# A change to a kernel

A Trainium2 kernel in raw Bass. Each change is traced through the code before it is run; then its result is given, and at the end why.

## The inputs

From the reference program:

~~~python
kernel_name = 'mk_xattn_ffn_d2_seqx_r4_0787e5'
~~~

The reference program's inputs, by name, type and shape:

~~~text
x: float32 [2, 1024, 256]
ctx_1024: float32 [2, 77, 256]
L0_xattn_Wq: float32 [256, 16, 64]
L0_xattn_Wk: float32 [256, 16, 64]
L0_xattn_Wv: float32 [256, 16, 64]
L0_xattn_scale_q: float32 [64]
L0_xattn_scale_k: float32 [64]
L0_xattn_Wo: float32 [16, 64, 256]
L0_xattn_bo: float32 [256]
L0_ffn_router_w: float32 [256, 8]
L0_ffn_w_in: float32 [8, 256, 256]
L0_ffn_b_in: float32 [8, 256]
L0_ffn_w_out: float32 [8, 256, 256]
L0_ffn_b_out: float32 [8, 256]
L1_xattn_W: float32 [256, 512]
L1_xattn_b: float32 [256]
L1_ffn_router_w: float32 [8, 256]
L1_ffn_router_b: float32 [8]
L1_ffn_w1: float32 [8, 1024, 256]
L1_ffn_b1: float32 [8, 1024]
L1_ffn_w2: float32 [8, 256, 1024]
L1_ffn_b2: float32 [8, 256]
~~~

## The kernel

This version passes the check below. Parts that the changes do not touch are left out, as marked.

~~~python
import math
from contextlib import ExitStack
import concourse.bass as bass
from concourse import mybir
F32, F16, I32, U32 = mybir.dt.float32, mybir.dt.float16, mybir.dt.int32, mybir.dt.uint32
ALU = mybir.AluOpType
ACT = mybir.ActivationFunctionType
AX = mybir.AxisListType
P = 128
RSQRT_SEED = 0x5F3759DF
def product(shape):
    r = 1
# ... lines 13 to 15 left out
def carve(region, at, shape, dt):
    size = 2 if dt == F16 else 4
    end = at + product(shape) * size
    v = region[:, at // 4:(end + 3) // 4]
    if dt != F32:
        v = v.bitcast(dt)
    if len(shape) > 1:
        names = [f"d{n}" for n in range(len(shape))]
        v = v.rearrange(f"p ({' '.join(names)}) -> p {' '.join(names)}", **dict(zip(names[1:], shape[1:])))
    return v, end
class LayerNorm:
    def __init__(self, n, sem, region, at, ps, D, tiles):
        self.n, self.ps = n, ps
        self.full32, at = carve(region, at, [2, D], F32)
        self.rows, at = carve(region, at, [2, 2 * D], F16)
        self.xT, at = carve(region, at, [2, 2 * D // P, P], F16)
# ... lines 32 to 35 left out
        self.before = n // 2 * tiles
# ... lines 37 to 42 left out
def slots_of_tiles(rows, experts, tiles):
    return (rows + experts * (tiles * P - 1)) // (tiles * P)
def build(nc, x, ctx_t, wq, wk, wv, scale_q, scale_k, wo, bo, rw0, w_in0, b_in0, w_out0, b_out0,
          cw1_t, cw2_t, cb, rw1_t, rb1, w1_t, b1, w2_t, b2, out):
    T, D = x.shape
    DC = D // P
# ... lines 49 to 51 left out
    DH = scale_q.shape[0]
# ... lines 53 to 58 left out
    E = rw0.shape[1]
    H0, H1 = b_in0.shape[1] * P // E, b1.shape[1] * P // E
    TILES = (1, 1)
    NSLOTS = [slots_of_tiles(2 * T, E, a) for a in TILES]
    NQS = [a * n for a, n in zip(TILES, NSLOTS)]
# ... lines 64 to 71 left out
    with ExitStack() as ctx:
# ... lines 73 to 75 left out
        def sem(name):
            if name not in sems:
                sems[name] = ctx.enter_context(nc.semaphore(name))
            return sems[name]
# ... lines 80 to 83 left out
        SLR = sb("slot_region", [P, 4096], F32)
# ... lines 85 to 87 left out
        wb_in, at = carve(WBR, 0, [E * 2 * DC * H0], F16)
        wb_out, at = carve(WBR, at, [E * 2 * (H0 // P) * D], F16)
# ... lines 90 to 93 left out
        zt, at = carve(W1R, 0, [NP, NB, 2 * P + PW], F32)
        pb2, at = carve(W1R, at, [KC * P], F32)
# ... lines 96 to 99 left out
        ctx_s, at = carve(W1R, ln1.end, [DC, NB * L], F32)
        cw2, at = carve(W1R, at, [DC, D], F32)
        cmb, at = carve(W1R, at, [DC, NB, P], F32)
        cmean, at = carve(W1R, at, [DC, NB], F32)
        cb_s, at = carve(W1R, at, [NB, D], F32)
        route0, _ = carve(W1R, ln1.end, [1700], F32)
        assert at <= 65536
        wk_s, at = carve(WBR, 0, [DC, HE], F32)
        wv_s, at = carve(WBR, at, [DC, HE], F32)
        wo_s, at = carve(WBR, at, [NP, D], F32)
        assert at <= 32768
        wq_h, at = carve(W2R, 0, [DC, HE], F16)
        wq_l, at = carve(W2R, at, [DC, HE], F16)
        kbh, at = carve(W2R, at, [NP, NB, 2, L], F16)
        kbl, at = carve(W2R, at, [NP, NB, 2, L], F16)
        vw, at = carve(W2R, at, [NB, KC, 2, D], F16)
        qsq, at = carve(W2R, at, [NP, P], F32)
        pb01, at = carve(W2R, at, [2, KC * P], F32)
        qh, at = carve(W2R, at, [NP, P], F16)
        ql, at = carve(W2R, at, [NP, P], F16)
        pth_at = at
        pth, at = carve(W2R, at, [KC, P], F16)
        ptl, at = carve(W2R, at, [KC, P], F16)
        bo_row, at = carve(W2R, at, [D], F32)
        ident_f, at = carve(W2R, at, [P], F32)
        head_sum, at = carve(W2R, at, [NP, NH], F32)
# ... lines 126 to 132 left out
        before = sb("before", [P, P], F32)
# ... lines 134 to 158 left out
        ROW1 = 2 * D + 4
        rows_dram = [nc.dram_tensor("normed_rows", [T, 2 * D], F16).ap(),
                     nc.dram_tensor("gated_rows", [T, ROW1 // 2], U32).ap()]
# ... lines 162 to 179 left out
            v = store.rearrange("p (e s n) -> p e s n", s=2, n=per)
            for e in range(E):
                for part in range(per // CH):
                    c = slice(part * CH, (part + 1) * CH)
                    big.append((e, (src[e, :, c], v[:, e, 0, c], v[:, e, 1, c])))
        A_CH = 16
        EARLY = 4
        own = A_CH - (B_CH - PRE)
        n = len(big) // 2
        big = big[:own] + big[n:n + EARLY] + big[own:n] + big[n + EARLY:]
        chunks += [c for e, c in big if e < E - 1] + [c for e, c in big if e == E - 1]
        NCH = len(chunks)
        LATE = 2 * (per // CH)
        WITH_SLOTS = range(PRE + A_CH, NCH - LATE)
        def by_pool(k):
            return 0 < k < WITH_SLOTS.start and k % 2 == 0
        def scaled(k):
            return sum(by_pool(n) for n in range(k + 1))
        spare, _ = carve(W2R, (E - 2) * 2 * CH * 4, [2, CH], F32)
        RINGED = range(PRE + A_CH + 2, NCH - LATE - 2)
        RIDES = {(4 if k < RINGED.stop else 6) + 2 * n: k for n, k in enumerate(WITH_SLOTS[EARLY:])}
        def raw(k):
            return spare[:, k % 2, :] if k in RINGED and k % 4 >= 2 else STG[:, k % 2, :]
        def staged(k):
            hi = chunks[k][1]
            v = raw(k)[:, 0:product(hi.shape[1:])]
            if len(hi.shape) == 3:
                v = v.rearrange("p (a b) -> p a b", a=hi.shape[1])
            return v
        moes = []
        for layer, (H, wa, wb, b_s) in enumerate(((H0, wb_in, wb_out, b_in0_s), (H1, w1s, w2s, b1_s))):
            m = Moe()
# ... lines 212 to 220 stand in the diff
                m.hh, at = carve(W1R, at, [2, m.HC, m.SW], F16)
                m.hl, at = carve(W1R, at, [2, m.HC, m.SW], F16)
                w_first, at = carve(W1R, at, [2, 2 * DC * H0], F16)
                assert at <= 65536
                m.b2, _ = carve(W2R, 65536 - 8192, [E * D], F32)
            else:
                m.hh, at = carve(WBR, 0, [2, m.HC, m.SW], F16)
                m.hl, at = carve(WBR, at, [2, m.HC, m.SW], F16)
                m.g, at = carve(WBR, at, [2, m.HC, m.SW], F32)
                assert at <= 24576
                m.b2, _ = carve(WBR, 24576, [E * D], F32)
            moes.append(m)
        w_slot = STG[:, :, :].rearrange("p a b -> p (a b)").bitcast(F16).rearrange("p (s n) -> p s n", n=H1)
        NG_BUF = 3
        yg, at = carve(WBR, 0, [NG_BUF, 2, D], F32)
        ln2 = LayerNorm(2, sem, WBR, at, half(0, 0), D, NT)
        ln3 = LayerNorm(3, sem, WBR, ln2.end, half(1, 0), D, NT)
        onehot1, at = carve(SLR, 0, [NT, P, 2], F16)
        route1, at = carve(SLR, at, [1700], F32)
        second, at = carve(SLR, at, [NQS[1]], F32)
        slot_gates, at = carve(SLR, at, [NQS[1]], F32)
        assert ln3.end <= 24576 and at <= 16384
        token_gates = gates[:, :, :].rearrange("p c t -> p (c t)").rearrange("p (t c) -> p t c", c=2)
        behind = route1[:, 1040:1040 + NQS[1]]
        routes = [route0, route1]
        onehots = [onehot0, onehot1]
        GP = 4
        groups = [(a, min(a + GP, KC)) for a in range(0, KC, GP)]
        NG = len(groups)
        score_banks = PSUM[:, 3:6, 0:6 * L].rearrange("p b (h k) -> p b h k", k=L)
        SSQ = bank[5][:, 320:320 + NH]
        LOG = [bank[5][:, 400:400 + E]] * 2
        LOG1 = [bank[4][:, 400:400 + E], bank[5][:, 400:400 + E]]
        q_ps = PSUM[:, 1:3, :].rearrange("p b (j t) -> p (b j) t", t=P)
        o_ps = bank[0][:, 0:D]
        kq_ps = bank[0][0:NH, 0:NB * L]
        trios = [range(j, min(j + 3, NP)) for j in range(0, NP, 3)]
        def trio_ps(home, j):
            return home[j // 3][:, j % 3 * PW:(j % 3 + 1) * PW]
        k_home, v_home = (bank[3], bank[4], bank[5]), (bank[1], bank[2], bank[6])
        def vw_pair(n):
            return bank[6 + n // 2 % 2].rearrange("p (a d) -> p a d", d=D)
        def vw_batch(k):
            return range(VW_STEP * k, VW_STEP * (k + 1)) if 0 <= k < VW_STEPS else ()
        c_ps = [bank[6][:, 0:D], bank[7][:, 0:D]]
        FULL = NP // 3
        LAST = slice(FULL * 6, NH)
        def slot_columns(m, j):
            return bank[7 * (j % 2)].bitcast(F16)[:, 0:2 * DC * m.SW].rearrange("p (c t) -> p c t", t=m.SW)
        def slot_banks(m, j):
            b = 5 if m.A == 2 else 5 + j % 2
            return PSUM[:, b:b + m.A, 0:D]
        def hidden(m, j):
            b = 1 + 2 * (j % 2)
            return PSUM[:, b:b + 2, :].rearrange("p b (c t) -> p (b c) t", t=m.SW)[:, 0:m.HC, :]
        def made(layer, n):
            return layer * NSLOTS[0] + n
        def up_done(layer, n):
            return (sem("half_up"), 2 * n) if layer else (sem("slot_h"), n)
        def gathered(layer, j):
            k = j % moes[layer].RING
            first = TILES[0] * len(range(k, NSLOTS[0], moes[0].RING)) if layer and k < moes[0].RING else 0
            return sem(f"rows_gathered{k}"), 16 * (first + TILES[layer] * (j // moes[layer].RING + 1))
        pairs = rv[:, 0:2, :, :].rearrange("p n b k -> p (n b k)")
        rows2_rstd, rows2_off = pairs[:, 0:4], pairs[:, 4:8]
        pairs = mv[:, 0:2, :, :].rearrange("p n b k -> p (n b k)")
        rows2_mv = pairs.rearrange("p (b o k) -> p b o k", b=2, o=2)
        rows2_var = rv[:, 2, :, :].rearrange("p b k -> p (b k)")
        block = ctx.enter_context(nc.Block())
        @block.sync
        def _(sp):
            def load(dst, src, name):
                sp.dma_start(dst, src).then_inc(sem(name), 16)
            def stage(k):
                if k in RINGED:
                    if k < RINGED.start + 2:
                        sp.wait_ge(sem("attn_done"), NT)
                    else:
                        sp.wait_ge(sem(f"chunk_lo{k % 2}"), k // 2 - 1)
                elif k >= 2:
                    sp.wait_ge(sem(f"chunk_lo{k % 2}"), k // 2)
                    if k == RINGED.stop:
                        sp.wait_ge(sem(f"chunk_lo{1 - k % 2}"), k // 2 - 1)
                loaded = sem(f"chunk_loaded{k % 4}")
                src = chunks[k][0]
                if src is None:
                    n = DC * E
                    for layer, w in enumerate((rw0, rw1_t)):
                        sp.dma_start(STG[:, k % 2, layer * n:(layer + 1) * n].rearrange("p (c e) -> p c e", c=DC),
                                     w.rearrange("(c p) e -> p c e", p=P)).then_inc(
                            loaded if layer else sem("router_loaded"), 16)
                    return
                dst = raw(k)[:, 0:product(src.shape[1:])]
                if len(src.shape) == 3:
                    dst = dst.rearrange("p (a b) -> p a b", a=src.shape[1])
                sp.dma_start(dst, src).then_inc(loaded, 16)
# ... lines 317 to 328 left out
            sp.wait_ge(sem("bo_zeroed"), 1)
# ... lines 330 to 340 left out
            sp.wait_ge(sem("vw_done"), NB * KC)
            rows_v = [r.rearrange("(t p) d -> t p d", p=P) for r in rows_dram]
            def keep_rows(o, i):
                sp.wait_ge(o.lo, i + 1)
                kept = rows_v[0][i] if o.n == 1 else rows_v[1][i, :, 0:D].bitcast(F16)
                sp.dma_start(kept, o.rows[:, i % 2, :]).then_inc(sem(f"rows_kept{o.n}_{i % 2}"), 16)
            stage(PRE)
            stage(PRE + 1)
            for i in range(NT):
                keep_rows(ln1, i)
                stage(PRE + 2 + i)
            yv = y_dram.rearrange("(j a p) d -> j p a d", a=TILES[0], p=P)
            def keep_y(j):
                sp.wait_ge(sem("y_ready"), j + 1)
                sp.dma_start(yv[j], moes[0].y[:, j % moes[0].YB]).then_inc(sem(f"y_kept0_{j % moes[0].YB}"), 16)
            for k in RINGED[0:2]:
                stage(k)
            load(moes[0].b2, b_out0.partition_broadcast(P), "b2_loaded0")
            for j in range(NSLOTS[0] + 4):
                if j + 4 in RIDES:
                    if j < 8:
                        sp.wait_ge(sem("slot_tr"), j + 1)
                    stage(RIDES[j + 4])
                elif j in (NSLOTS[0] - 3, NSLOTS[0] - 1):
                    stage(NCH - LATE + (j > NSLOTS[0] - 3))
                if j >= 4:
                    keep_y(j - 4)
            for k in range(NCH - LATE + 2, NCH):
                stage(k)
            for i in range(NT):
                keep_rows(ln3, i)
                if i == 0:
                    load(moes[1].b2, b2.partition_broadcast(P), "b2_loaded1")
            ov = out[1:T + 1, :].rearrange("(t p) d -> p t d", p=P)
            sp.wait_ge(sem("linear_added"), NT)
            for t in (slice(0, NT // 2), slice(NT // 2, NT)):
                sp.dma_start(ov[:, t, :], X[:, t, :]).then_inc(sem("residual_out"), 16)
# ... lines 378 to 383 stand in the diff
            g = nc.gpsimd
            chain = [0]
            def link(ins):
                chain[0] += 1
                ins.then_inc(sem("pool_chain"), 1)
                pool.wait_ge(sem("pool_chain"), chain[0])
            link(g.memset(neghalf[:, :], -0.5))
            flat = head_sum.rearrange("p j h -> p (j h)")
            link(g.memset(flat, 0.0))
            link(g.memset(flat[0:DH, 0:NP * NH:NH + 2], 1.0))
            g.memset(flat[DH:P, 1:NP * NH:NH + 2], 1.0).then_inc(sem("heads_ready"), 1)
            pool.wait_ge(sem("heads_ready"), 1)
            g.memset(zt, 0.0).then_inc(sem("zt_zeroed"), 1)
            spread = pb2[0:NH, 0:NP * P]
            link(g.memset(spread, 1.0))
            link(g.affine_select(out=spread, in_=spread, compare_op=ALU.is_ge, fill=0.0, base=0,
                                 pattern=[[1, NP * P]], channel_multiplier=-DH))
            g.affine_select(out=spread, in_=spread, compare_op=ALU.is_ge, fill=0.0, base=DH - 1,
                            pattern=[[-1, NP * P]], channel_multiplier=DH).then_inc(sem("spread_ready"), 1)
            for t in (ident_h[:, :], ident_f):
                link(g.memset(t, 0.0))
                link(g.affine_select(out=t, in_=t, compare_op=ALU.not_equal, fill=1.0, base=0,
                                     pattern=[[-1, P]], channel_multiplier=1))
            g.memset(bo_row, 0.0).then_inc(sem("bo_zeroed"), 1)
            link(g.memset(pb01[:, :, NS:KC * P], 0.0))
            link(g.memset(pb2[:, NS:KC * P], 0.0))
            g.memset(pb2[:, NS:NS + 1], PS)
            g.memset(pb01[:, :, NS:NS + 1], PS)
            link(g.memset(ones[:, :], 1.0))
            link(g.affine_select(out=before[:, :], in_=ones[:, :], compare_op=ALU.is_gt, fill=0.0, base=0,
                                 pattern=[[1, P]], channel_multiplier=-1))
            link(g.iota(first8[:, :], pattern=[[-1, E]], base=E, channel_multiplier=0,
# ... lines 416 to 433 left out
                pool.wait_ge(sem("variances"), n + 1)
                at = 2 * (n % 2)
                g.tensor_tensor(rows2_rstd[:, at:at + 2], rows2_var[:, at:at + 2], neghalf[:, 0:1].to_broadcast([P, 2]),
                                ALU.pow).then_inc(sem("powers"), 1)
            def q_rms(i):
                pool.wait_ge(sem("q_ms"), i + 1)
                v = rq[:, i % 2, :]
                link(g.tensor_tensor(v, v, neghalf[:, 0:1].to_broadcast([P, NH]), ALU.pow))
            def p_rows(i):
                return pb[i % 3][:, 0:NS].rearrange("p (h k) -> p h k", k=L)
            def scale_scores(i):
                pool.wait_ge(sem("scores_shifted"), i + 1)
                g.tensor_tensor(p_rows(i), p_rows(i), rq[:, i % 2, :, None].to_broadcast([P, NH, L]),
                                ALU.mult).then_inc(sem("scores_scaled"), 1)
            def norm_weights(i):
                pool.wait_ge(sem("row_sums"), i + 1)
                g.tensor_tensor(p_rows(i), p_rows(i), rs[:, :, None].to_broadcast([P, NH, L]),
                                ALU.mult).then_inc(sem("weights_ready"), 1)
            for s in range(NT + 9):
                if 0 <= s - 3 < NT:
                    q_rms(s - 3)
                    scale_scores(s - 3)
                if s < NT:
                    rstd(ln0, s)
                if 0 <= s - 6 < NT:
                    rstd(ln1, s - 6)
                if 0 < s < PRE and s % 2 == 0:
                    split_lo(s)
                if 0 <= s - 4 < NT:
                    norm_weights(s - 4)
                if 0 <= s - 6 < NT and (PRE + s - 6) % 2 == 0:
                    split_lo(PRE + s - 6)
# ... lines 466 to 473 stand in the diff
                        in_=rows_dram[layer],
                        in_offset=bass.IndirectOffsetOnAxis(ap=index[:, q:q + 1], axis=0)).then_inc(
                        gathered(layer, j)[0], 16)
            def slot_rows(layer):
                pool.wait_ge(sem("routed"), layer + 1)
                for b in range(2):
                    pool.wait_ge(sem(f"rows_kept{1 + 2 * layer}_{b}"), 16 * (NT // 2))
                m = moes[layer]
                if layer == 1:
                    pool.wait_ge(sem("gates_kept"), 16)
                for j in range(m.AHEAD):
                    gather_rows(layer, j)
                if layer == 1:
                    pool.wait_ge(sem("back_ready"), 1)
                for j in range(m.NSLOT + 3 * layer):
                    if j + m.AHEAD < m.NSLOT:
                        gather_rows(layer, j + m.AHEAD)
                    if layer == 1 and j >= 3:
                        scatter_y(j - 3)
                if layer == 0:
                    for b in range(m.YB):
                        pool.wait_ge(sem(f"y_kept0_{b}"), 16 * len(range(b, m.NSLOT, m.YB)))
            def gather_y(layer, i, ring):
                n = ring.shape[1]
                for c in range(2):
                    if i >= n:
                        pool.wait_ge(sem(f"y_used{layer}"), 2 * (i - n) + c + 1)
                    g.indirect_dma_start(
                        out=ring[:, i % n, c, :], out_offset=None, in_=y_dram,
                        in_offset=bass.IndirectOffsetOnAxis(ap=slots[:, i, c:c + 1], axis=0)).then_inc(
                        sem(f"y_gathered{layer}_{i % n}"), 16)
            def scatter_y(j):
                m = moes[1]
# ... lines 507 to 511 left out
                g.indirect_dma_start(
                    out=out, out_offset=bass.IndirectOffsetOnAxis(ap=back[:, j:j + 1], axis=0),
                    in_=m.y[:, j % m.YB, 0, :], in_offset=None, compute_op=ALU.add).then_inc(sem("y_scattered"), 16)
# ... lines 515 to 524 left out
        def _(act):
# ... lines 526 to 539 left out
            for g, js in enumerate(trios):
                act.wait_ge(sem("vt_done"), g + 1)
                for h in range(2):
                    rows = slice(h * DH, (h + 1) * DH)
                    s_.activation(zt[rows, js[0]:js[-1] + 1, :, P + h * L:P + (h + 1) * L],
                                  v_home[g][rows, 0:len(js) * PW].rearrange("p (j b k) -> p j b k", b=NB, k=L),
# ... lines 546 to 548 left out
            def k_hi():
                act.wait_ge(sem("k_normed"), 1)
                act.wait_ge(sem("kb_zeroed"), 2)
                for h in range(2):
                    rows = slice(h * DH, (h + 1) * DH)
                    s_.activation(kbh[rows, :, :, h, :], kf[rows].rearrange("p j (b k) -> p j b k", b=NB),
# ... lines 555 to 573 left out
            def norm_hi(o, i):
# ... lines 575 to 579 left out
                s_.activation(o.rows[:, i % 2, 0:D], o.full32[:, i % 2, :], ACT.Copy).then_inc(o.hi, 1)
            def columns(o, i, user, earlier=0):
# ... lines 582 to 584 left out
                s_.activation(o.xT[:, i % 2], o.ps, ACT.Copy).then_inc(o.cols, 1)
# ... lines 586 to 646 left out
            def slot_cols(j):
                m = moes[0]
                act.wait_ge(sem("slot_tr"), j + 1)
                if j >= 2:
                    act.wait_ge(*up_done(0, j - 1))
                s_.activation(m.xT[:, j % 2], slot_columns(m, j), ACT.Copy).then_inc(sem("slot_cols"), 1)
            def gelu(layer, j):
                m = moes[layer]
                v = m.g[:, j % 2]
                act.wait_ge(sem("h_biased"), made(layer, j + 1))
                s_.activation(v, v, ACT.Gelu_apprx_tanh).then_inc(sem("gelu"), 1)
                act.wait_ge(sem("gelu"), made(layer, j + 1))
                if j >= 2:
                    act.wait_ge(sem("slot_y"), made(layer, j - 1))
# ... lines 661 to 665 left out
            for s in range(NSLOTS[0] + 1):
                if s < NSLOTS[0]:
                    slot_cols(s)
# ... lines 669 to 672 left out
            act.wait_ge(sem("y_ready"), made(0, NSLOTS[0]))
# ... lines 674 to 691 left out
            def gate(j):
                m = moes[1]
                act.wait_ge(sem("y_ready"), made(1, j + 1))
                v = m.y[:, j % m.YB, 0, :]
# ... lines 696 to 705 left out
        def _(dve):
# ... lines 707 to 728 left out
            link(v.tensor_scalar(kp, kq_ps, 1.0 / DH, RMS_EPS, ALU.mult, ALU.add))
            link(v.tensor_scalar(y.bitcast(I32), kp.bitcast(I32), -0.5, float(RSQRT_SEED), ALU.mult, ALU.add))
            for n in range(3):
                link(v.tensor_tensor(t, y, y, ALU.mult))
                link(v.scalar_tensor_tensor(out=t, in0=t, scalar=-0.5, in1=kp, op0=ALU.mult, op1=ALU.mult))
                ins = v.scalar_tensor_tensor(out=y, in0=t, scalar=1.5, in1=y, op0=ALU.add, op1=ALU.mult)
# ... lines 735 to 750 left out
            def mean():
                dve.wait_ge(sem("ctx_loaded"), 16)
                link(v.tensor_reduce(cmean, ctx_s.rearrange("p c (b k) -> p c b k", b=NB), axis=AX.X, op=ALU.add))
                v.tensor_scalar(cmb, cmean[:, :, :, None].to_broadcast([P, DC, NB, P]), 1.0 / L, None,
                                ALU.mult).then_inc(sem("mean_ready"), 1)
            def mean_bias():
                dve.wait_ge(sem("cb_loaded"), 32)
                dve.wait_ge(sem("mean_done"), 1)
                v.tensor_tensor(cb_s, vw_pair(0), cb_s, ALU.add).then_inc(sem("ctx_bias_ready"), 1)
# ... lines 760 to 769 left out
            def k_lo():
                for h in range(2):
                    dve.wait_ge(sem("kb_hi"), h + 1)
                    rows = slice(h * DH, (h + 1) * DH)
                    v.tensor_tensor(kbl[rows, :, :, h, :], kf[rows].rearrange("p j (b k) -> p j b k", b=NB),
                                    kbh[rows, :, :, h, :], ALU.subtract).then_inc(sem("kb_ready"), 1)
# ... lines 776 to 781 left out
            def norm_lo(o, i):
                dve.wait_ge(o.hi, i + 1)
                r = o.rows[:, i % 2, :]
                v.tensor_tensor(r[:, D:2 * D], o.full32[:, i % 2, :], r[:, 0:D], ALU.subtract).then_inc(o.lo, 1)
            def q_ms(i):
# ... lines 787 to 791 left out
                v.tensor_scalar(rq[:, i % 2, :], SSQ, 1.0 / DH, RMS_EPS, ALU.mult, ALU.add).then_inc(sem("q_ms"), 1)
# ... lines 793 to 808 left out
            def sums(i):
# ... lines 810 to 812 left out
                link(v.tensor_reduce(rs[:, :], pb[i % 3][:, 0:NS].rearrange("p (h k) -> p h k", k=L), axis=AX.X,
                                     op=ALU.add))
# ... lines 815 to 824 left out
            def add_attn(i):
                dve.wait_ge(sem("attn_done"), i + 1)
                dve.wait_ge(ln0.full, i + 1)
                v.scalar_tensor_tensor(out=X[:, i, :], in0=o_ps, scalar=1.0 / (WS * PS), in1=X[:, i, :],
                                       op0=ALU.mult, op1=ALU.add).then_inc(sem("attn_added"), 1)
                dve.wait_ge(sem("attn_added"), i + 1)
            def logits(layer, i):
# ... lines 832 to 834 left out
                else:
                    if i == 0:
                        dve.wait_ge(sem("rb_loaded"), 16)
                    v.scalar_tensor_tensor(out=lg[:, i, :], in0=LOG1[i % 2], scalar=1.0 / WS, in1=rbb[:, :],
                                           op0=ALU.mult, op1=ALU.add).then_inc(sem("logits_read"), 1)
# ... lines 840 to 883 left out
            def route(layer):
                r = routes[layer]
                SW, NQ, NSLOT = moes[layer].SW, NQS[layer], NSLOTS[layer]
# ... lines 887 to 909 left out
                link(v.scalar_tensor_tensor(out=te(masked), in0=te(oh[0]), scalar=NEG, in1=cur, op0=ALU.mult, op1=ALU.add))
# ... lines 911 to 916 left out
                v.tensor_tensor(hot, oh[0], oh[1], ALU.add).then_inc(sem("hot"), 1)
                sums = counts[:, 48:64]
                dve.wait_ge(sem("route_exp"), 2 * layer + 2)
                link(v.tensor_reduce(sums, te(cut(7)), axis=AX.X, op=ALU.add))
# ... lines 921 to 923 left out
                else:
                    link(v.reciprocal(token_gates[:, :, 0], sums))
                    v.scalar_tensor_tensor(out=token_gates[:, :, 1], in0=m2, scalar=-1.0, in1=token_gates[:, :, 0],
                                           op0=ALU.add, op1=ALU.mult).then_inc(sem("gates_ready"), 1)
# ... lines 928 to 930 left out
                link(v.tensor_tensor_scan(incl, ones[:, 0:NT * E], tot, 0.0, ALU.mult, ALU.add))
# ... lines 932 to 937 left out
                link(v.tensor_scalar(ci, cnt, float(SW - 1), None, ALU.add))
                link(v.tensor_scalar(ci, ci, SW.bit_length() - 1, None, ALU.logical_shift_right))
                link(v.tensor_copy(tiles, ci))
                link(v.tensor_tensor_scan(tend, ones[:, 0:E], tiles, 0.0, ALU.mult, ALU.add))
                link(v.tensor_tensor(base, tend, tiles, ALU.subtract))
                link(v.scalar_tensor_tensor(out=base, in0=base, scalar=float(SW), in1=start, op0=ALU.mult,
                                            op1=ALU.subtract))
                link(v.tensor_tensor(masked, incl, tot, ALU.subtract))
                link(v.tensor_tensor(et(masked), et(masked), base[:, :, None].to_broadcast([P, E, NT]), ALU.add))
                pos = cand
                link(v.tensor_tensor(te(pos), bank[7][:, 256:256 + NT * E].rearrange("p (t e) -> p t e", e=E),
                                     masked.rearrange("p (e t) -> p t e", e=E), ALU.add))
                both = r[:, P:3 * P].rearrange("p (c n) -> p c n", c=2)
                link(v.tensor_tensor(both, both, pos[:, None, :].to_broadcast([P, 2, NT * E]), ALU.mult))
                link(v.tensor_reduce(hot[:, 0:2 * NT].rearrange("p (c t) -> p c t", c=2),
                                     both.rearrange("p c (t e) -> p c t e", e=E), axis=AX.X, op=ALU.add))
                link(v.tensor_copy(slots[:, :, :], hot[:, 0:2 * NT].rearrange("p (c t) -> p t c", c=2)))
                rr, qq = (r[:, k:k + NT].bitcast(F16).rearrange("p (t c) -> p t c", c=2) for k in (1280, 1296))
                places, tiles_of = (w[:, 0:2 * NT].bitcast(U32).rearrange("p (t c) -> p t c", c=2) for w in (hot, tot))
                link(v.tensor_scalar(tiles_of, slots[:, :, :], P.bit_length() - 1, None, ALU.logical_shift_right))
                link(v.tensor_copy(qq, tiles_of))
                def twice(n, count):
                    return iota_r[:, None, 0:n, :].to_broadcast([P, count, n, 2])
                def per_token(w, n):
                    return w[:, :, None, :].to_broadcast([P, w.shape[1], n, 2])
                at_q = r[:, 128:128 + NT * NQ].bitcast(F16).rearrange("p (t q c) -> p t q c", q=NQ, c=2)
                link(v.tensor_scalar(places, slots[:, :, :], P - 1, None, ALU.bitwise_and))
                link(v.tensor_copy(rr, places))
                link(v.tensor_tensor(at_q, twice(NQ, NT), per_token(qq, NQ), ALU.is_equal))
                v.tensor_tensor(at_q, at_q, per_token(tokens[:, :, :], NQ), ALU.mult).then_inc(sem("places"), 1)
                for half in range(2):
                    n = slice(half * NT // 2, (half + 1) * NT // 2)
                    v.tensor_tensor(onehots[layer][:, n, :, :], twice(P, NT // 2), per_token(rr[:, n, :], P),
                                    ALU.is_equal).then_inc(sem("rows_hot"), 1)
                ge_e = r[:, 1376:1376 + NSLOT * (E - 1)].rearrange("p (s e) -> p s e", e=E - 1)
                link(v.tensor_tensor(ge_e, iota_r[:, 0:NSLOT, 0:1].to_broadcast([P, NSLOT, E - 1]),
                                     tend[:, None, 0:E - 1].to_broadcast([P, NSLOT, E - 1]), ALU.is_ge))
                es = r[:, 1376 + NSLOT * (E - 1):1376 + NSLOT * E]
                link(v.tensor_reduce(es, ge_e, axis=AX.X, op=ALU.add))
                link(v.tensor_copy(expert[:, 0, 0:NSLOT], es))
                link(v.tensor_scalar(expert[:, 1, 0:NSLOT], es, float(2 * DC * moes[layer].H), None, ALU.mult))
                dve.wait_ge(sem("tokens_done"), layer + 1)
                sign, which = (r[:, k:k + NQ] for k in (1344, 1408))
                link(v.tensor_scalar(sign, bank[6][:, 0:NQ], 0.0, -2.0, ALU.is_lt, ALU.mult))
                link(v.scalar_tensor_tensor(out=which, in0=sign, scalar=1.0, in1=bank[6][:, 0:NQ], op0=ALU.add,
                                            op1=ALU.mult))
                v.tensor_scalar(index[:, 0:NQ], which, -1.0, 0.0, ALU.add, ALU.max).then_inc(sem("routed"), 1)
                if layer == 1:
                    dve.wait_ge(sem("behind_ready"), 1)
                    link(v.tensor_scalar(second, sign, -0.5, None, ALU.mult))
# ... lines 988 to 1002 stand in the diff
                m = moes[1]
                if j >= 1:
                    dve.wait_ge(sem("half_up"), 2 * (j - 1) + a + 1)
                half = slice(a * m.H // 2, (a + 1) * m.H // 2)
                src = m.wa[:, bass.ds(expert_of[j] * (2 * DC * m.H), 2 * DC * m.H)].rearrange("p (s n) -> p s n", n=m.H)
                v.tensor_copy(w_slot[:, :, half], src[:, :, half]).then_inc(sem("slot_weights"), 1)
            def slot_bias(layer, j):
                m = moes[layer]
                dve.wait_ge(*up_done(layer, j + 1))
                if j >= 2:
                    dve.wait_ge(sem("h_lo"), made(layer, j - 1))
                bias = m.b[:, bass.ds(expert_of[j] * m.HC, m.HC)]
                v.scalar_tensor_tensor(out=m.g[:, j % 2], in0=hidden(m, j), scalar=1.0 / WS,
                                       in1=bias[:, :, None].to_broadcast([P, m.HC, m.SW]),
                                       op0=ALU.mult, op1=ALU.add).then_inc(sem("h_biased"), 1)
            def slot_lo(layer, j):
                m = moes[layer]
                dve.wait_ge(sem("h_hi"), made(layer, j + 1))
                v.tensor_tensor(m.hl[:, j % 2], m.g[:, j % 2], m.hh[:, j % 2], ALU.subtract).then_inc(sem("h_lo"), 1)
            def slot_out(layer, j):
                m = moes[layer]
                dve.wait_ge(sem("slot_y"), made(layer, j + 1))
                if j >= m.YB:
                    if layer == 0:
                        dve.wait_ge(sem(f"y_kept0_{j % m.YB}"), 16 * (j // m.YB))
                    else:
                        dve.wait_ge(sem("y_scattered"), 16 * (j - m.YB + 1))
                b2 = m.b2[:, bass.ds(expert_of[j] * D, D)]
                v.scalar_tensor_tensor(out=m.y[:, j % m.YB], in0=slot_banks(m, j), scalar=1.0 / WS,
                                       in1=b2[:, None, :].to_broadcast([P, m.A, D]),
                                       op0=ALU.mult, op1=ALU.add).then_inc(sem("y_ready"), 1)
            def first_weights(j):
                m = moes[0]
                if j >= 2:
                    dve.wait_ge(*up_done(0, j - 1))
# ... lines 1038 to 1040 left out
            def slots_of_first():
                for k in WITH_SLOTS[0:EARLY]:
                    split_lo(k)
                for b in range(2):
                    dve.wait_ge(sem(f"chunk_lo{b}"), B_CH // 2)
                dve.wait_ge(sem("b_in0_loaded"), 16)
                dve.wait_ge(sem("b2_loaded0"), 16)
                n = NSLOTS[0]
                for s in range(n + LAG + 2):
                    if 0 <= s - LAG - 2 < n:
                        slot_out(0, s - LAG - 2)
                    if s < n:
                        expert_at(s)
                        first_weights(s)
                    if 0 <= s - 1 < n:
                        slot_bias(0, s - 1)
                    if 0 <= s - LAG < n:
                        slot_lo(0, s - LAG)
                    if s - 1 in RIDES:
                        split_lo(RIDES[s - 1])
            def slots_of_last():
                dve.wait_ge(sem("b1_loaded"), 16)
                dve.wait_ge(sem("b2_loaded1"), 16)
                for b in range(2):
                    dve.wait_ge(sem(f"chunk_lo{b}"), NCH // 2)
                n = NSLOTS[1]
                for s in range(-1, n + LAG + 1):
                    if 0 <= s - LAG - 1 < n and s != n:
                        slot_out(1, s - LAG - 1)
                    if s == n - 1:
                        slot_lo(1, s - 1)
                        slot_out(1, s - LAG)
                    if s + 1 == 0:
# ... lines 1074 to 1082 stand in the diff
                    if 0 <= s < n:
                        slot_bias(1, s)
                    if 0 <= s - 1 < n and s != n - 1:
                        slot_lo(1, s - 1)
            def add_linear(i):
                dve.wait_ge(ln2.full, i + 1)
                dve.wait_ge(sem("linear_done"), i + 1)
                v.scalar_tensor_tensor(out=X[:, i, :], in0=c_ps[i % 2], scalar=1.0 / WS, in1=X[:, i, :],
                                       op0=ALU.mult, op1=ALU.add).then_inc(sem("linear_added"), 1)
            route(0)
            slots_of_first()
            for k in range(NCH - LATE, NCH - LATE + 2):
                split_lo(k)
            def mark(ins):
                chain[0] += 1
                ins.then_inc(sem("dve_chain"), 1)
                return chain[0]
            for s in range(NT + 9):
                a, b = s - 2, s - 5
                if 0 <= a < NT:
                    dve.wait_ge(sem(f"y_gathered0_{a % NG_BUF}"), 32 * (a // NG_BUF + 1))
                    v.scalar_tensor_tensor(out=X[:, a, :], in0=yg[:, a % NG_BUF, 0, :], scalar=gates[:, 0, a:a + 1],
                                           in1=X[:, a, :], op0=ALU.mult, op1=ALU.add).then_inc(sem("y_used0"), 1)
                if 0 <= b < NT:
                    add_linear(b)
                if 0 <= a < NT:
                    dve.wait_ge(sem("y_used0"), 2 * a + 1)
                    v.scalar_tensor_tensor(out=X[:, a, :], in0=yg[:, a % NG_BUF, 1, :], scalar=gates[:, 1, a:a + 1],
                                           in1=X[:, a, :], op0=ALU.mult, op1=ALU.add).then_inc(sem("y_used0"), 1)
                if 0 <= b < NT:
                    dve.wait_ge(sem("linear_added"), b + 1)
                    stat_b = mark(v.bn_stats(st6[:, ln3.n, :], X[:, b, :]))
                if 0 <= a < NT:
# ... lines 1116 to 1152 left out
        def _(pe):
# ... lines 1154 to 1211 left out
            def transposed(o, i):
# ... lines 1213 to 1215 left out
                for c in range(2 * DC):
                    last = t.transpose(o.ps[:, c, :], o.rows[:, i % 2, c * P:(c + 1) * P], ident_h[:, :])
                last.then_inc(o.tr, 1)
            def q_proj(i):
# ... lines 1220 to 1225 left out
                xT = ln0.xT[:, i % 2]
                for j in range(NP):
                    w = slice(j * P, (j + 1) * P)
                    for dc in range(DC):
                        last = three(q_ps[:, j, :], wq_h[:, dc, w], wq_l[:, dc, w], xT[:, dc, :], xT[:, DC + dc, :],
# ... lines 1231 to 1275 left out
            def logits(layer, o, i):
# ... lines 1277 to 1284 left out
                for dc in range(DC):
                    last = three((LOG1 if layer else LOG)[i % 2], o.xT[:, i % 2, dc, :], o.xT[:, i % 2, DC + dc, :], rws[:, 0, layer, dc, :],
# ... lines 1287 to 1320 left out
            def route(layer):
# ... lines 1322 to 1328 left out
                NQ = NQS[layer]
# ... lines 1330 to 1332 left out
                    if i % (NT // 2) == 0:
                        pe.wait_ge(sem("rows_hot"), 2 * layer + i // (NT // 2) + 1)
                    for c in range(2):
                        last = mm(bank[6][:, 0:NQ], onehots[layer][:, i, :, c], at_q[:, i, :, c],
                                  i + c == 0, i + c == NT)
                last.then_inc(sem("tokens_done"), 1)
                idle_work(10 if layer else 14)
            weights_at = {}
            def slot_tr(layer, j):
                m = moes[layer]
                pe.wait_ge(*gathered(layer, j))
                if j >= 2:
                    pe.wait_ge(sem("slot_cols"), made(layer, j - 1))
                cols = slot_columns(m, j)
                for a in range(m.A):
                    for c in range(2 * DC):
                        last = t.transpose(cols[:, c, a * P:(a + 1) * P], m.rows[:, j % m.RING, a, c * P:(c + 1) * P],
                                           ident_h[:, :])
                last.then_inc(sem("slot_tr"), 1)
            def slot_up_first(j):
                m = moes[0]
                per = DC * m.H
                w = w_first[:, j % 2, :]
                pe.wait_ge(sem("first_weights"), j + 1)
                pe.wait_ge(sem("slot_cols"), j + 1)
                if j >= 2:
                    pe.wait_ge(sem("h_biased"), j - 1)
                xT, ps = m.xT[:, j % 2], hidden(m, j)
                for hc in range(m.HC):
                    for dc in range(DC):
                        o = dc * m.H + hc * P
                        last = three(ps[:, hc, :], w[:, o:o + P], w[:, per + o:per + o + P],
                                     xT[:, dc, :], xT[:, DC + dc, :], dc == 0, dc == DC - 1)
# ... lines 1366 to 1375 stand in the diff
                        w = slice(hc * P, (hc + 1) * P)
                        for dc in range(DC):
                            last = three(ps[:, hc, :], w_slot[:, dc, w], w_slot[:, DC + dc, w],
                                         xT[:, dc, :], xT[:, DC + dc, :], dc == 0, dc == DC - 1)
                    last.then_inc(sem("half_up"), 1)
            def slot_down(layer, j):
                m = moes[layer]
                per = DC * m.H
                e = weights_at[j]
                pe.wait_ge(sem("h_lo"), made(layer, j + 1))
                if j >= 3 - m.A:
                    pe.wait_ge(sem("y_ready"), made(layer, j - 2 + m.A))
                for hc in range(m.HC):
                    wh = m.wb[:, bass.ds(e + hc * D, D)]
                    wl = m.wb[:, bass.ds(e + (per + hc * D), D)]
                    for a in range(m.A):
                        c = slice(a * P, (a + 1) * P)
                        last = three(slot_banks(m, j)[:, a, :], m.hh[:, j % 2, hc, c], m.hl[:, j % 2, hc, c], wh, wl,
                                     hc == 0, hc == m.HC - 1)
                last.then_inc(sem("slot_y"), 1)
            def slots_of(layer):
                m = moes[layer]
                n = m.NSLOT
                pe.wait_ge(sem("routed"), layer + 1)
                chunks_in = B_CH if layer == 0 else NCH
                pe.wait_ge(sem("chunk_lo0"), chunks_in // 2)
                pe.wait_ge(sem("chunk_lo1"), chunks_in // 2)
# ... lines 1403 to 1409 stand in the diff
                    if 0 <= s - 1 < n:
                        if layer == 0:
                            slot_up_first(s - 1)
                        else:
                            slot_up_last(s - 1)
                    if 0 <= s - LAG - 1 < n and not early:
                        slot_down(layer, s - LAG - 1)
            def linear(i):
                pe.wait_ge(ln2.cols, i + 1)
                if i >= 2:
                    pe.wait_ge(sem("linear_added"), i - 1)
                xT = ln2.xT[:, i % 2]
                for dc in range(DC):
                    three(c_ps[i % 2], xT[:, dc, :], xT[:, DC + dc, :], wc[:, 0, dc, :], wc[:, 1, dc, :], dc == 0, False)
                for n in range(2):
                    last = mm(c_ps[i % 2], ident_h[:, :], ctx_bias[:, i // (NT // NB), n, :], False, n == 1)
                last.then_inc(sem("linear_done"), 1)
            route(0)
            slots_of(0)
            for s in range(NT + 8):
                if 0 <= s - 3 < NT:
                    transposed(ln2, s - 3)
                if 0 <= s - 6 < NT:
                    transposed(ln3, s - 6)
                if 0 <= s - 3 < NT:
                    linear(s - 3)
                if 0 <= s - 7 < NT:
                    logits(1, ln3, s - 7)
            route(1)
            slots_of(1)
def kernel(**inputs):
    import numpy as np
# ... lines 1442 to 1444 left out
    D = a["x"].shape[-1]
    P_ = 128
    E = a["L0_ffn_b_in"].shape[0]
# ... lines 1448 to 1480 left out
    T = arrays["x"].shape[0]
    rows = 1 + T + slots_of_tiles(2 * T, E, 1) * P
    out = nc.dram_tensor("out", (rows, D), F32, kind="ExternalOutput").ap()
# ... lines 1484 to 1486 left out
~~~

## The check

Each version is built for the chip and then run in the instruction-level simulator with its race detector on. The run must end, and the outputs must be finite and agree with the reference within bounds. A version can fail by a data race, a semaphore race, a deadlock, NaN or inf, wrong values, a read of memory that it has not written, or a refusal by the build. The simulator fills memory that was never written with NaN and refuses most reads of bytes that still belong to an earlier tile.

## Change 1, to the kernel above

~~~diff
--- before.py
+++ after.py
@@ -212,9 +212,10 @@
             m.H, m.HC, m.wa, m.wb, m.b = H, H // P, wa, wb, b_s
             m.A, m.NSLOT, m.NQ = TILES[layer], NSLOTS[layer], NQS[layer]
             m.SW = m.A * P
-            m.RING, m.AHEAD, m.YB = ((8, 5, 6), (8, 4, 4))[layer]
-            m.rows, at = carve(SLR, 0, [m.RING, m.A, (2 * D, ROW1)[layer]], F16)
-            m.xT, at = carve(SLR, at, [2, 2 * DC, m.SW], F16)
+            m.RING, m.AHEAD, m.YB = ((8, 5, 6), (7, 4, 4))[layer]
+            m.XB = (2, 3)[layer]
+            m.xT, at = carve(SLR, 0, [m.XB, 2 * DC, m.SW], F16)
+            m.rows, at = carve(SLR, at, [m.RING, m.A, (2 * D, ROW1)[layer]], F16)
             m.y, at = carve(SLR, at, [m.YB, m.A, D], F32)
             if layer == 0:
                 m.g, at = carve(W1R, 65536 - 8192, [2, m.HC, m.SW], F32)
@@ -378,6 +379,14 @@
             sp.wait_ge(sem("gates_ready"), 2)
             sp.dma_start(rows_v[1][:, :, D:D + 2].bitcast(F32).rearrange("t p k -> p t k"), token_gates).then_inc(sem("gates_kept"), 16)
             sp.wait_ge(sem("gates_kept"), 16)
+            m = moes[1]
+            for j in range(m.NSLOT):
+                sp.wait_ge(*gathered(1, j))
+                if j >= m.XB:
+                    sp.wait_ge(*up_done(1, j - m.XB + 1))
+                for c in range(2 * DC):
+                    sp.dma_start(m.xT[:, j % m.XB, c, :], m.rows[:, j % m.RING, 0, c * P:(c + 1) * P],
+                                 transpose=True).then_inc(sem("slot_turned"), 16)
             sp.wait_ge(sem("y_scattered"), 16 * NSLOTS[1])
         @block.gpsimd
         def _(pool):
@@ -466,8 +475,11 @@
             def gather_rows(layer, j):
                 m = moes[layer]
                 for a in range(m.A):
-                    if j >= m.RING:
-                        pool.wait_ge(sem("slot_cols" if layer else "slot_tr"), made(layer, j - m.RING + 1))
+                    if j >= m.RING and layer == 0:
+                        pool.wait_ge(sem("slot_tr"), j - m.RING + 1)
+                    elif j >= m.RING:
+                        pool.wait_ge(sem("slot_gated"), j - m.RING + 1)
+                        pool.wait_ge(sem("slot_turned"), 64 * (j - m.RING + 1))
                     q = m.A * j + a
                     g.indirect_dma_start(
                         out=m.rows[:, j % m.RING, a, :].bitcast((F16, U32)[layer]), out_offset=None,
@@ -988,15 +1000,12 @@
                     link(v.scalar_tensor_tensor(out=sign, in0=which, scalar=0.0, in1=behind, op0=ALU.is_equal,
                                                 op1=ALU.mult))
                     v.tensor_tensor(back, sign, which, ALU.add).then_inc(sem("back_ready"), 1)
-            def slot_cols(j):
+            def slot_gate(j):
                 m = moes[1]
-                dve.wait_ge(sem("slot_tr"), made(1, j + 1))
-                if j >= 2:
-                    dve.wait_ge(*up_done(1, j - 1))
+                dve.wait_ge(*gathered(1, j))
                 pair = m.rows[:, j % m.RING, 0, 2 * D:ROW1].bitcast(F32)
                 v.scalar_tensor_tensor(out=slot_gates[:, j:j + 1], in0=pair[:, 1:2], scalar=second[:, j:j + 1],
-                                       in1=pair[:, 0:1], op0=ALU.mult, op1=ALU.add)
-                v.tensor_copy(m.xT[:, j % 2], slot_columns(m, j)).then_inc(sem("slot_cols"), 1)
+                                       in1=pair[:, 0:1], op0=ALU.mult, op1=ALU.add).then_inc(sem("slot_gated"), 1)
             def expert_at(j):
                 expert_of[j] = dve.value_load(expert[0:1, 0, j:j + 1], min_val=0, max_val=E - 1)
             def slot_weights(j, a):
@@ -1074,9 +1083,9 @@
                         expert_at(0)
                         for a in range(2):
                             slot_weights(0, a)
-                        slot_cols(0)
+                        slot_gate(0)
                     elif s + 1 < n:
-                        slot_cols(s + 1)
+                        slot_gate(s + 1)
                         expert_at(s + 1)
                         for a in range(2):
                             slot_weights(s + 1, a)
@@ -1366,10 +1375,10 @@
                 last.then_inc(sem("slot_h"), 1)
             def slot_up_last(j):
                 m = moes[1]
-                pe.wait_ge(sem("slot_cols"), made(1, j + 1))
+                pe.wait_ge(sem("slot_turned"), 64 * (j + 1))
                 if j >= 2:
                     pe.wait_ge(sem("h_biased"), made(1, j - 1))
-                xT, ps = m.xT[:, j % 2], hidden(m, j)
+                xT, ps = m.xT[:, j % m.XB], hidden(m, j)
                 for a in range(2):
                     pe.wait_ge(sem("slot_weights"), 2 * j + a + 1)
                     for hc in range(a * m.HC // 2, (a + 1) * m.HC // 2):
@@ -1403,7 +1412,8 @@
                 for s in range(n + LAG + 1):
                     if s < n:
                         weights_at[s] = pe.value_load(expert[0:1, 1, s:s + 1], min_val=0, max_val=(E - 1) * 2 * DC * m.H)
-                        slot_tr(layer, s)
+                        if layer == 0:
+                            slot_tr(layer, s)
                     early = layer == 1 and s == n
                     if early:
                         slot_down(layer, s - LAG - 1)
~~~

### Trace

1. Hunks in diff order.
- Moe carve: layer 1 `RING` goes 8 to 7, a new `m.XB` is (2, 3), and `xT` moves ahead of `rows` in SLR for both layers.
- Sync tail: a new loop issues `2 * DC` transposing DMAs per slot from `m.rows` to `m.xT`, all on `sem("slot_turned")`.
- `gather_rows`: layer 1 reuse now waits on `slot_gated` and `slot_turned`.
- DVE: `slot_cols` becomes `slot_gate`, which waits on `gathered` and increments `slot_gated`; the PSUM copy is gone.
- `slots_of_last`: both call sites are renamed.
- `slot_up_last`: waits `slot_turned` 64*(j+1) and indexes xT by `j % m.XB`.
- `slots_of`: `slot_tr` runs for layer 0 only, so layer 1 leaves banks 0 and 7.

2. Sizes. `both = r[:, P:3 * P]` holds 2*NT*E values, so NT*E = 128. The spacing of 1280 and 1296 fits NT = 16, hence E = 8, T = 2048 and NSLOT = (4096 + 8*127)//128 = 39. The constant 64 per slot equals 2*DC*16 with DC = 2, so D = 256. ROW1 = 516, or 1032 bytes.

3. Does SLR (16384 bytes) still hold everything?
- Layer 0: xT 2*4*128*2 = 2048; rows 8*1024 = 8192, to 10240; y 6*1024 = 6144, to 16384. It fits exactly, with the same total as before.
- Layer 1: xT 3*1024 = 3072; rows 7*1032 = 7224, to 10296; y 4096, to 14392.
- `onehot1` takes 16*512 = 8192 and route1 takes 6800, to 14992, where `second` and `slot_gates` begin. They end at 14992 + 2*156 = 15304.
The layer 1 buffers stop below `second`, so the smaller ring serves its purpose.

4. Can the moved buffers overwrite live routing data? The first four gathers cover bytes 3072..7200, inside `onehot1`. Its last reader is the `tokens_done` matmul, and `routed` follows `dve.wait_ge(sem("tokens_done"), layer + 1)`; Pool waits `routed`. Slots 4 to 6 reach 10296, into route1, after `pool.wait_ge(sem("back_ready"), 1)`. The transposes write bytes 0..3072 only after `gathered(1, 0)`, hence after `routed`. These overlaps are ordered.

5. Is the new DMA legal? It is issued from SP, fp16, SBUF to SBUF, 128 by 128. The Trainium skill's DMA page wants HWDGE, a 2-byte dtype, a partition count that is a multiple of 16, and 32-byte SBUF alignment. Destinations start at multiples of 256 bytes inside the region. Sources start at 3072 + 1032*k + 256*c, and 1032 mod 32 = 8, so slot 1 begins 8 bytes past a 32-byte boundary. The constraint does not name a side, though its sibling row concerns the destination. Whether the builder enforces it on the source is not shown, so a refusal remains possible rather than established. All DMA transposes in the printed code are on SP, and the Pool gathers do not transpose, so two transposing streams do not appear.

6. Is there a wait cycle? Sync reaches the loop after `gates_kept`, which Pool also needs, so the order is right. At j = 3 sync waits `up_done(1, 1)`, half_up >= 2, meaning slot 0 is consumed and its xT buffer (3 % 3 = 0) is free. Pool at j = 3 gathers slot 7, needing `slot_gated` >= 1 and `slot_turned` >= 64; both concern slot 0. At j = 34, slot 38 needs 32 and 2048, concerning slot 31. DVE's `slot_gate(s + 1)` needs only a gather already issued ahead. Sync's final `y_scattered` wait comes after the loop. No cycle shows.

7. Did a removed wait protect something? The old `slot_tr` and `up_done` waits guarded bank 0/7 and xT reuse; xT reuse is now guarded by sync's `up_done`. `slot_gates` previously completed under the following copy; now it has its own increment. ACT's `gate` waits `y_ready`, posted later by the same FIFO engine. `second` is written through `link` before the slots start. That side is complete.

8. Does the gather semaphore still count correctly with RING 7? For j = 0, k = 0: `first` = len(range(0, 39, 8)) = 5, so the value is 16*6. For j = 7 it is 16*7. Ring slot 7 is used by layer 0 only. Slot j + 7 is gathered only after both consumers of slot j, so each `rows_gathered{k}` carries at most one outstanding gather.

9. Does `slot_turned` identify which slot landed? Sync at j = 0 waits `gathered(1, 0)` and issues four DMAs, +64 in all. At j = 1 and j = 2 `if j >= m.XB` is false, so it waits only for a gather and issues four more each. Nothing on sync waits for `slot_turned`. Up to twelve transposes, total +192, can therefore be in flight on one semaphore.

10. PE's first wait is `slot_turned` >= 64. The Trainium skill's DMA page states that a DMA's 16 increments come from up to 16 engines finishing independently, and that two in-flight DMAs sharing one semaphore can satisfy the earlier threshold with the later one's increments. For example, 60 increments from slot 0 and 4 from slot 1 give 64 while part of `xT[:, 0]` has not landed. Issue from one SP queue does not help, since completion is not FIFO per issuing engine.

11. Could another wait close this? PE also waits `slot_weights` and, from j = 2, `h_biased`; neither depends on the transposes of slot j. Sync's `up_done` at j = 3 still permits slots 1, 2 and 3 together, so the ambiguity recurs for 128, 192 and so on. Pool's `slot_turned` 64*(j - 6) has the same weakness before it overwrites rows. The other rings use separate semaphores: `chunk_loaded{k % 4}`, `rows_kept{o.n}_{i % 2}`, `y_kept0_{...}`, `rows_gathered{k}`. The new stream departs from that.

12. Ranking: the shared-count fault is present from the first layer 1 slot, because slots 0 to 2 are issued with no completion wait between them. The detector should report that PE's wait can be met by different increments, ahead of the resulting data race on xT. The source alignment is the main competing possibility. The forecast is a semaphore race on `slot_turned`.

Verdict before the run: it fails with a semaphore race (chance of passing: 13 in 100).

### Result

The version failed with a semaphore race.

~~~text
SemaphoreRace: Pool (I-1226) waits for semaphore $170 slot_turned >= 64, which can be met by SP (I-316) (incremented it to 16), SP (I-317) (incremented it to 32), SP (I-318) (incremented it to 48), SP (I-319) (incremented it to 64) and also by SP (I-318) (incremented it to 48), SP (I-319) (incremented it to 64), SP (I-321) (incremented it to 80), SP (I-322) (incremented it to 96): on hardware the wait may pass after either.
~~~

## Trying a fix

Steps 9 to 11 found this fault. The message's Pool wait, `slot_turned >= 64`, is the `gather_rows` wait for layer 1 slot 0; SP (I-316) to (I-319) are its four transposes, while (I-321) and (I-322) belong to slot 1. Both consumers, Pool and PE, need a count per `xT` buffer, as `up_done` already separates one buffer's uses.

~~~diff
--- before.py
+++ after.py
@@ -283,4 +283,7 @@
             first = TILES[0] * len(range(k, NSLOTS[0], moes[0].RING)) if layer and k < moes[0].RING else 0
             return sem(f"rows_gathered{k}"), 16 * (first + TILES[layer] * (j // moes[layer].RING + 1))
+        def slot_turned(j):
+            n = moes[1].XB
+            return sem(f"slot_turned{j % n}"), 32 * DC * (j // n + 1)
         pairs = rv[:, 0:2, :, :].rearrange("p n b k -> p (n b k)")
         rows2_rstd, rows2_off = pairs[:, 0:4], pairs[:, 4:8]
@@ -387,5 +390,5 @@
                 for c in range(2 * DC):
                     sp.dma_start(m.xT[:, j % m.XB, c, :], m.rows[:, j % m.RING, 0, c * P:(c + 1) * P],
-                                 transpose=True).then_inc(sem("slot_turned"), 16)
+                                 transpose=True).then_inc(slot_turned(j)[0], 16)
             sp.wait_ge(sem("y_scattered"), 16 * NSLOTS[1])
         @block.gpsimd
@@ -480,5 +483,5 @@
                     elif j >= m.RING:
                         pool.wait_ge(sem("slot_gated"), j - m.RING + 1)
-                        pool.wait_ge(sem("slot_turned"), 64 * (j - m.RING + 1))
+                        pool.wait_ge(*slot_turned(j - m.RING))
                     q = m.A * j + a
                     g.indirect_dma_start(
@@ -1376,5 +1379,5 @@
             def slot_up_last(j):
                 m = moes[1]
-                pe.wait_ge(sem("slot_turned"), 64 * (j + 1))
+                pe.wait_ge(*slot_turned(j))
                 if j >= 2:
                     pe.wait_ge(sem("h_biased"), made(1, j - 1))
~~~

Slot j + 3 adds to the same semaphore only after `half_up` shows that PE consumed slot j, hence after PE's wait for all four transposes. Its increments are also ordered after those that Pool counts. Each semaphore reaches 13 * 64 = 832, and no space or wait cycle is added. The remaining risk is a fault in the SBUF to SBUF transpose itself, with sources off 32-byte alignment, or a left-out use of the old layer 1 semaphores. A pass is likely. Chance of passing: 80 in 100.

The patched version passed the check.

The pass bears out the shared count as the fault, and it cures it: each `xT` buffer has its own semaphore, and its next use follows PE's wait. The three slots in flight and the transposing path are kept, with no wait added. Source alignment did not stop the build or the simulation, but the patched version was not run on a chip. PE's wait, which the message does not name, was mended in the same patch and not tested alone.

## Why change 1 failed

A threshold identifies a transfer only if no later transfer's increments can fill it. The Trainium skill's DMA page gives this rule, and the message shows it broken. Before the change, `slot_tr` and `slot_cols` each rose in layer 1 by one per slot from one in-order engine, so a count named its slot. By the DMA page a chip is exposed too: Pool could gather over rows still being transposed, or PE could read stale `xT`.

The trace in hindsight. Steps 9, 10 and 11 decided it, and they hold.

Step 12 forecasts a report on PE's wait, but the message names Pool's. The cause is the same.

The sizes recount correctly: 39 slots, 10296, 14392, 15304, and `gathered` values 16*6 and 16*7.

Step 5 left source alignment open. The patched version keeps the same source addresses, so the builder and simulator accept them.

Step 7 touches ACT's `gate`, whose later lines are left out.

Step 8 is false for the failing version where it says slot j + 7 is gathered "only after both consumers of slot j": with the shared count slot j's transposes may still be reading. Its conclusion about `rows_gathered{k}` stands, because `slot_gated` follows a wait on `gathered(1, j)`.

Step 11's "The other rings use separate semaphores" is too wide: it holds for the four it names, but the layer 1 `m.y` ring is released by the single semaphore `y_scattered`. The lines of `scatter_y` that would show how its scatters are ordered are left out. The finding on `slot_turned` does not rest on that sentence.

To carry over. When a change issues DMAs for several buffers ahead of any completion wait, check whether a later buffer's increments can reach an earlier buffer's threshold, at every waiter, including the one that refills the DMA's source. Here one semaphore per buffer, with reuse gated on a consumer that waited for it, removes the ambiguity.
